# A change to a kernel

A Trainium2 kernel in raw Bass. Each change is traced through the code before it is run; then its result is given, and at the end why.

## The inputs

From the reference program:

~~~python
kernel_name = 'mk_macaron_d1_jaxref_r8_032874'
_drawn_inputs = setup_inputs
def setup_inputs(seed: int=0):
    np.random.seed(seed)
    _w = jnp.asarray
    def _L0_attn_setup():
        import jax, jax.numpy as jnp
        import numpy as np
        BATCH, SEQ, D_MODEL, N_HEADS, D_HEAD = (2, 256, 256, 16, 128)
        ATTN_SCALE = np.sqrt(D_HEAD).astype(np.float32)
        IGNORE = jnp.float32(-100000.0)
        key = jax.random.key(seed)
        ks = jax.random.split(key, 5)
        init = 1.0 / np.sqrt(D_MODEL)
        return {'x': jax.random.normal(ks[0], (BATCH, SEQ, D_MODEL), jnp.float32), 'W_Q': jax.random.normal(ks[1], (N_HEADS, D_MODEL, D_HEAD), jnp.float32) * init, 'W_K': jax.random.normal(ks[2], (N_HEADS, D_MODEL, D_HEAD), jnp.float32) * init, 'W_V': jax.random.normal(ks[3], (N_HEADS, D_MODEL, D_HEAD), jnp.float32) * init, 'W_O': jax.random.normal(ks[4], (N_HEADS, D_HEAD, D_MODEL), jnp.float32) * init, 'b_Q': jnp.zeros((N_HEADS, D_HEAD), jnp.float32), 'b_K': jnp.zeros((N_HEADS, D_HEAD), jnp.float32), 'b_V': jnp.zeros((N_HEADS, D_HEAD), jnp.float32), 'b_O': jnp.zeros((D_MODEL,), jnp.float32)}
    _L0_attn_in = _L0_attn_setup()
    def _L0_ffn_setup():
        import jax, jax.numpy as jnp
        import numpy as np
        H = 256
        E = 8
        TOP_K = 2
        I_MOE = 176
        I_SH = 704
        BS, NT = (2, 64)
        key = jax.random.key(seed)
        ks = jax.random.split(key, 7)
        s = lambda d: (1.0 / np.sqrt(d)).astype(np.float32)
        return {'hidden_states': jax.random.normal(ks[0], (BS, NT, H), jnp.float32), 'gate_w': jax.random.normal(ks[1], (E, H), jnp.float32) * s(H), 'w1': jax.random.normal(ks[2], (E, 2 * I_MOE, H), jnp.float32) * s(H), 'w2': jax.random.normal(ks[3], (E, H, I_MOE), jnp.float32) * s(I_MOE), 'shared_gate_up_w': jax.random.normal(ks[4], (2 * I_SH, H), jnp.float32) * s(H), 'shared_down_w': jax.random.normal(ks[5], (H, I_SH), jnp.float32) * s(I_SH), 'shared_gate_w': jax.random.normal(ks[6], (1, H), jnp.float32) * s(H)}
    _L0_ffn_in = _L0_ffn_setup()
    _d = {'L0_attn_x': _L0_attn_in['x'], 'L0_attn_W_Q': _L0_attn_in['W_Q'], 'L0_attn_W_K': _L0_attn_in['W_K'], 'L0_attn_W_V': _L0_attn_in['W_V'], 'L0_attn_W_O': _L0_attn_in['W_O'], 'L0_attn_b_Q': _L0_attn_in['b_Q'], 'L0_attn_b_K': _L0_attn_in['b_K'], 'L0_attn_b_V': _L0_attn_in['b_V'], 'L0_attn_b_O': _L0_attn_in['b_O'], 'L0_ffn_gate_w': _L0_ffn_in['gate_w'], 'L0_ffn_w1': _L0_ffn_in['w1'], 'L0_ffn_w2': _L0_ffn_in['w2'], 'L0_ffn_shared_gate_up_w': _L0_ffn_in['shared_gate_up_w'], 'L0_ffn_shared_down_w': _L0_ffn_in['shared_down_w'], 'L0_ffn_shared_gate_w': _L0_ffn_in['shared_gate_w']}
    _x0 = _d['L0_attn_x']
    _d['L0_attn_x'] = jax.random.normal(jax.random.fold_in(jax.random.key(seed), 1), (4, 256, 256), dtype=_x0.dtype)
    del _x0
    return _d
def setup_inputs(seed=0):
    import zlib
    import numpy as np
    out = dict(_drawn_inputs(seed))
    spreads = {'L0_attn_b_Q': (0.0, 0.1),
     'L0_attn_b_K': (0.0, 0.1),
     'L0_attn_b_V': (0.0, 0.1),
     'L0_attn_b_O': (0.0, 0.1)}
    factors = {}
    for name, (base, spread) in spreads.items():
        noise = np.random.default_rng([zlib.crc32(name.encode()), seed]).standard_normal(out[name].shape)
        drawn = base * np.exp(spread * noise) if base else spread * noise
        out[name] = jnp.asarray(drawn.astype(out[name].dtype))
    for name, factor in factors.items():
        out[name] = (out[name] * factor).astype(out[name].dtype)
    return out
~~~

## The kernel

This version passes the check below. Parts that the changes do not touch are left out, as marked.

~~~python
import numpy as np
import concourse.bass as bass
from concourse import mybir
from contextlib import ExitStack
FP32 = mybir.dt.float32
FP32R = mybir.dt.float32r
BF16 = mybir.dt.bfloat16
I32 = mybir.dt.int32
ALU = mybir.AluOpType
ACT = mybir.ActivationFunctionType
AX = mybir.AxisListType
P = 128
BATCH, SEQ, D = 4, 256, 256
TOK = BATCH * SEQ
NT = TOK // P
KD = D // P
HALF = 512
NE = 8
TOP_K = 2
IM = 176
IC = IM // 2
ISH = 704
SC = -(-ISH // P)
LASTW = ISH - (SC - 1) * P
assert 2 * LASTW == P
CH = 2 * KD * P
WGU = 2 * KD * ISH
STW = 3 * D
NG = NE + 1
# ... lines 30 to 47 stand in the diff
C_ID = 0
C_DESC = C_ID + P
C_M128 = C_DESC + NE
C_LT = C_M128 + NT
C_MI = C_LT + NE * NE
# ... lines 53 to 59 stand in the diff
C_ONE = C_U + P
C_COL = C_ONE + P
C_MASK = C_COL + P
C_N = C_MASK + 3 * P
def constants():
    c = np.zeros((P, C_N), np.float32)
    r = np.arange(P)
    c[:, C_ID:C_ID + P] = np.eye(P)
    c[:, C_U:C_U + P] = r[:, None] < r[None, :]
    c[:, C_ONE:C_ONE + P] = 1.0
    diagonal = np.where(r[None, :] <= r[:, None], -BIG, -IGNORE)
# ... lines 71 to 73 left out
    c[:, C_DESC:C_DESC + NE] = NE - np.arange(NE)
    c[:, C_M128:C_M128 + NT] = P * np.arange(NT)
    e = np.arange(NE)
    c[:, C_LT:C_LT + NE * NE] = (e[None, :] < e[:, None]).reshape(-1)
# ... lines 78 to 84 stand in the diff
    return c
def macaron(nc, x_in, consts, wgate, wgu, wd, w1, w2, wqkv, wo, bqkv, bo, out):
    ctx = ExitStack()
    with ctx:
        def sbuf(name, shape, dt=FP32, stack=ctx):
            return stack.enter_context(nc.sbuf_tensor(name, shape, dt))
# ... lines 91 to 97 stand in the diff
        xT_h = sbuf("xT_h", [P, KD, TOK], FP32R)
        xT_l = sbuf("xT_l", [P, KD, TOK], FP32R)
        wg_h = sbuf("wg_h", [P, KD, P], FP32R)
        wg_l = sbuf("wg_l", [P, KD, P], FP32R)
        wgu_h = sbuf("wgu_h", [P, WGU], FP32R)
        wgu_l = sbuf("wgu_l", [P, WGU], FP32R)
        wd_h = sbuf("wd_h", [P, SC, D], FP32R)
        wd_l = sbuf("wd_l", [P, SC, D], FP32R)
        w1_h = sbuf("w1_h", [P, NE, KD, 2 * IM], FP32R)
        w1_l = sbuf("w1_l", [P, NE, KD, 2 * IM], FP32R)
        rank_w = sbuf("rank_w", [P, 2, P], BF16)
        stats = sbuf("stats", [P, NT, 6])
        mv = sbuf("mv", [P, NT, 2])
# ... lines 111 to 118 stand in the diff
        area_l = sbuf("area_l", [P, 2 * NE * D], FP32R)
        assert QKV + 2 * D <= NST * STW and QKV + 2 * TOK + 2 * D <= 2 * NE * D
        w_raw, wo_raw = area[:, 0:QKV], area[:, QKV:QKV + 2 * D]
        bias_all = sbuf("bias_all", [P, 3, NH])
# ... lines 123 to 127 left out
        def attn_w(t, kind):
# ... lines 129 to 133 left out
        def split_matmuls(pe, psum, lhs, rhs, first, last):
            pe.matmul(psum, lhs[0], rhs[0], start=first, stop=False)
            pe.matmul(psum, lhs[0], rhs[1], start=False, stop=False)
            return pe.matmul(psum, lhs[1], rhs[0], start=False, stop=last)
        HT = NT // 2
        def norm_sems(tag):
            return {n: sem(f"{n}_{tag}") for n in ("stats", "mv", "rstd", "xn", "xt", "xth", "xtl")}
        def norm_stats(dve, s, half, loaded=None):
            for j in range(half * HT, (half + 1) * HT):
                if loaded is not None:
                    dve.wait_ge(loaded[j // 2], 16)
                dve.bn_stats(stats[:, j, :], x_res[:, j, :]).then_inc(s["stats"], 1)
# ... lines 146 to 148 left out
        def norm_rstd(pool, s, half):
            js = slice(half * HT, (half + 1) * HT)
            pool.wait_ge(s["mv"], (half + 1) * HT)
            pool.tensor_tensor(rstd[:, js], mv[:, js, 1], cst[:, C_EPS:C_EPS + HT], ALU.add).then_inc(s["rstd"], 1)
            pool.wait_ge(s["rstd"], 2 * half + 1)
            pool.tensor_tensor(rstd[:, js], rstd[:, js], cst[:, C_NH:C_NH + HT], ALU.pow).then_inc(s["rstd"], 1)
        def norm_apply(dve, s, half):
            dve.wait_ge(s["rstd"], 2 * half + 2)
            for j in range(half * HT, (half + 1) * HT):
                dve.tensor_scalar(xn[:, j, :], x_res[:, j, :], mv[:, j, 0:1], rstd[:, j:j + 1],
                                  ALU.subtract, ALU.mult).then_inc(s["xn"], 1)
        def norm_turn(pe, s, half, banks):
            pe.wait_ge(s["xn"], (half + 1) * HT)
            for k in range(KD):
                for j in range(HT):
                    last = pe.transpose(bank[banks[k]][:, j * P:(j + 1) * P],
                                        xn[:, half * HT + j, k * P:(k + 1) * P], ident)
                last.then_inc(s["xt"], 1)
        def norm_high(act, s, half, banks):
            for k in range(KD):
                act.wait_ge(s["xt"], KD * half + k + 1)
                act.activation(xT_h[:, k, half * HALF:(half + 1) * HALF], bank[banks[k]][:, :],
                               ACT.Copy).then_inc(s["xth"], 1)
        def norm_low(dve, s, half, banks):
            cols = slice(half * HALF, (half + 1) * HALF)
            for k in range(KD):
                dve.wait_ge(s["xth"], KD * half + k + 1)
                dve.tensor_tensor(xT_l[:, k, cols], bank[banks[k]][:, :], xT_h[:, k, cols].bitcast(FP32),
                                  ALU.subtract).then_inc(s["xtl"], 1)
        def norm_wait(pe, s, half):
            pe.wait_ge(s["xth"], KD * (half + 1))
            pe.wait_ge(s["xtl"], KD * (half + 1))
        norm1, norm2, norm3 = norm_sems("norm1"), norm_sems("norm2"), norm_sems("norm3")
        def ffn(tag, first, n, after):
            loc = ExitStack()
            with loc:
                def sb(name, shape, dt=FP32):
                    return sbuf(f"{name}_{tag}", shape, dt, loc)
# ... lines 187 to 193 stand in the diff
                rows = sb("rows", [P, 4, D])
                xe, ye = [[rows[:, a + b, :] for b in range(2)] for a in (0, 2)]
                lgT = xe + ye
                xeT_h = [sb(f"xeT_h{b}", [P, KD * P], FP32R) for b in range(2)]
# ... lines 198 to 208 stand in the diff
                heT_l = [sb(f"heT_l{b}", [IC, 2 * P], FP32R) for b in range(2)]
                lg = sb("lg", [P, NT, NG])
                dl = sb("dl", [P, NT, NE])
                sc = sb("sc", [P, NT, NE])
                sel = sb("sel", [P, TOP_K, NT, NE])
                assigned = sb("assigned", [P, NT + 1, NE], BF16)
# ... lines 215 to 228 stand in the diff
                gates_r = sb("gates_r", [P, 2, NT])
                cw2 = sb("cw2", [P, NT])
                if first:
                    s_x = [sem(f"s_x{j}") for j in range(0, NT, 2)]
                    s_cst, s_cst2 = sem("s_cst"), sem("s_cst_later")
                    s_gate_in, s_gh, s_gl = sem("s_gate_in"), sem("s_gate_high"), sem("s_gate_low")
                s_stage = [sem(f"s_stage{b}_{tag}") for b in range(NST)]
                s_wh = sem(f"s_wh_{tag}")
                s_wl = sem(f"s_wl_{tag}")
                s_wlp = sem(f"s_wlp_{tag}")
# ... lines 239 to 249 left out
                s_hot = sem(f"s_hot_{tag}")
                s_inv = sem(f"s_inv_{tag}")
                s_tok = sem(f"s_tok_{tag}")
# ... lines 253 to 255 left out
                s_hh = sem(f"s_hh_{tag}")
                s_hl = sem(f"s_hl_{tag}")
                s_dn = sem(f"s_dn_{tag}")
                s_dnv = sem(f"s_dnv_{tag}")
                s_xe = [sem(f"s_xe{b}_{tag}") for b in range(2)]
# ... lines 261 to 270 left out
                s_ye = sem(f"s_ye_{tag}")
                s_yst = [sem(f"s_yst{b}_{tag}") for b in range(2)]
                s_add = sem(f"s_add_{tag}")
                s_out = None if first else sem("s_out")
                jobs = []
                if first:
                    for c in range(SC - 1):
                        cols = slice(c * CH, (c + 1) * CH if c < SC - 2 else WGU)
                        jobs.append((wgu[:, cols], wgu_h[:, cols], wgu_l[:, cols]))
                    for a in range(0, SC, 3):
                        jobs.append((wd[:, a:a + 3, :], wd_h[:, a:a + 3, :], wd_l[:, a:a + 3, :]))
                    early = len(jobs)
                    for e in range(NE):
                        jobs.append((w1[:, e], w1_h[:, e], w1_l[:, e]))
                else:
# ... lines 286 to 292 stand in the diff
                    if lows(q, False):
                        eng.wait_ge(s_wl, lows(q, False))
                    if lows(q, True):
                        eng.wait_ge(s_wlp, lows(q, True))
                def flat(ap):
                    return ap.rearrange("p a b -> p (a b)") if len(ap.shape) == 3 else ap
                def job_high(act, q):
                    src, high, _ = jobs[q]
                    act.wait_ge(s_stage[q % NST], 16 * (q // NST + 1))
                    rows, cols = flat(high).shape
                    act.activation(flat(high), stage[q % NST][0:rows, 0:cols], ACT.Copy).then_inc(s_wh, 1)
                def job_low(eng, q, done):
                    _, high, low = jobs[q]
                    eng.wait_ge(s_wh, q + 1)
# ... lines 307 to 315 stand in the diff
                def attention_high(act, t):
                    if t == 0:
                        act.wait_ge(s_wraw, 16)
                    cols = slice(t * (QKV // 3), (t + 1) * (QKV // 3))
                    act.activation(area_h[:, cols], w_raw[:, cols], ACT.Copy).then_inc(s_qh, 2)
                def attention_low(dve, t):
                    dve.wait_ge(s_qh, 2 * (t + 1))
                    cols = slice(t * (QKV // 3), (t + 1) * (QKV // 3))
                    ins = dve.tensor_tensor(area_l[:, cols], w_raw[:, cols], area_h[:, cols].bitcast(FP32),
# ... lines 325 to 330 left out
                def _(sp):
                    if first:
                        xv = x_in.rearrange("(j p) d -> p j d", p=P)
                        def load_x(j):
                            sp.dma_start(x_res[:, j:j + 2, :], xv[:, j:j + 2, :]).then_inc(s_x[j // 2], 16)
# ... lines 336 to 342 stand in the diff
                        rows, cols = flat(high).shape
                        sp.dma_start(stage[q % NST][0:rows, 0:cols], flat(src)).then_inc(s_stage[q % NST], 16)
                        if first and q == 0:
                            for j in range(HT, NT, 2):
                                load_x(j)
                            sp.dma_start(cst[:, C_U:C_N], consts[:, C_U:C_N]).then_inc(s_cst2, 16)
                        if q in XN_OUT:
                            j = XN_OUT.index(q) * HT
# ... lines 351 to 368 stand in the diff
                            sp.wait_ge(s_add, TOP_K * (j + 1))
                            sp.wait_ge(s_dnv, j + 1)
                            sp.dma_start(ov[:, j, :], x_res[:, j, :]).then_inc(s_out, 16)
                        sp.wait_ge(s_out, 16 * NT)
                @block.gpsimd
                def _(pool):
                    if first:
# ... lines 376 to 408 stand in the diff
                            job_high(act, q)
                    def logits_out(half):
                        act.wait_ge(s_lgt, half + 1)
                        for a in range(2):
                            act.activation(lgT[2 * half + a][0:NG, :], bank[6][0:NG, a * D:(a + 1) * D],
                                           ACT.Copy).then_inc(s_lgt_sb, 1)
                    def shared_silu(c):
                        act.wait_ge(s_up, c + 1)
                        if c >= 2:
                            act.wait_ge(s_hl, c - 1)
# ... lines 419 to 425 left out
                    def shared_high(c):
                        act.wait_ge(s_hm, c + 1)
                        w = width(c)
                        act.activation(hT_h[0:w, c % SC, :], hs[c % 2][0:w, :], ACT.Copy).then_inc(s_hh, 1)
# ... lines 430 to 504 left out
                def _(dve):
                    steps = [0]
                    def link(ins):
                        steps[0] += 1
                        ins.then_inc(s_route, 1)
                        dve.wait_ge(s_route, steps[0])
# ... lines 511 to 529 left out
                    def shared_mul(c):
# ... lines 531 to 534 left out
                        else:
                            dve.tensor_tensor(hs[c % 2][0:LASTW, :], hs[c % 2][0:LASTW, :],
                                              bank[2 * (c % 2)][0:LASTW, :], ALU.mult).then_inc(s_hm, 1)
                    def shared_low(c):
                        dve.wait_ge(s_hh, c + 1)
                        w = P if c % SC < SC - 1 else LASTW
                        dve.tensor_tensor(hT_l[0:w, c % SC, :], hs[c % 2][0:w, :],
                                          hT_h[0:w, c % SC, :].bitcast(FP32), ALU.subtract).then_inc(s_hl, 1)
                    def shared_out(j):
                        dve.wait_ge(s_dn, j + 1)
                        dve.scalar_tensor_tensor(x_res[:, j, :], bank[6 + j % 2][:, 0:D], gates_r[:, 1, j:j + 1],
                                                 x_res[:, j, :], ALU.mult, ALU.add).then_inc(s_dnv, 1)
                    def slots():
# ... lines 548 to 564 left out
                        dve.tensor_reduce(slot_f[:, :], sel[:, :, :, :].rearrange("p t a b -> p (t a) b"),
                                          op=ALU.add, axis=AX.X).then_inc(s_route, 1)
                        steps[0] += 1
                        dve.wait_ge(s_route, steps[0])
                        dve.tensor_copy(slot_i[:, :], slot_f[:, :]).then_inc(s_slot, 1)
                        dve.wait_ge(s_slot, 1)
                        copies = [P, TOP_K * NT, NM]
                        dve.tensor_scalar(slot_tile[:, :], slot_i[:, :], -P, None, ALU.bitwise_and).then_inc(s_slot, 1)
                        dve.tensor_scalar(slot_row[:, :], slot_i[:, :], P - 1, None, ALU.bitwise_and).then_inc(s_slot, 1)
                        dve.wait_ge(s_slot, 2)
                        link(dve.tensor_tensor(tile_hot[:, :, :], slot_tile[:, :].unsqueeze(2).to_broadcast(copies),
                                               cst[:, C_MP:C_MP + NM].unsqueeze(1).to_broadcast(copies),
# ... lines 577 to 592 stand in the diff
                                               end[0:1, :].unsqueeze(1).to_broadcast([1, NM, NE]), ALU.is_ge))
                        link(dve.tensor_reduce(tile_f[0:1, :], tile_cmp[0:1, :, :], op=ALU.add, axis=AX.X))
                        dve.tensor_scalar(tile_e[0:1, :], tile_f[0:1, :], float(NE - 1), None,
# ... lines 596 to 604 stand in the diff
                        link(dve.reciprocal(gates_r[:, :, :], gates_r[:, :, :]))
                        link(dve.tensor_scalar(gates_r[:, :, :], gates_r[:, :, :], 0.5, None, ALU.mult))
                        link(dve.tensor_tensor(cw2[:, :], gates[:, 0, :], gates_r[:, 0, :], ALU.mult))
                    def lows_of(qs):
                        for q in qs:
                            if q not in by_pool:
                                job_low(dve, q, s_wl)
                    if first:
                        norm_stats(dve, n, 0, s_x)
# ... lines 614 to 620 stand in the diff
                        lows_of(before[1:])
                        dve.wait_ge(s_cst2, 16)
                        dve.tensor_copy(rank_w[:, :, :].rearrange("p a b -> p (a b)"),
                                        cst[:, C_U:C_ONE + P]).then_inc(s_rw, 1)
# ... lines 625 to 628 left out
                    lows_of(late_of[0])
# ... lines 630 to 633 left out
                    route()
                    lows_of(late_of[1])
                    shared_low(1)
                    for c in range(2, SC):
# ... lines 638 to 651 stand in the diff
                        lows_of(late_of[c])
                        shared_low(c)
                    def tile_low(m, b):
                        dve.wait_ge(s_txh, m + 1)
                        dve.tensor_tensor(xeT_l[b][:, :], bank[b][:, 0:KD * P], xeT_h[b][:, :].bitcast(FP32),
# ... lines 657 to 661 left out
                    def inner_mul(m, b):
                        dve.wait_ge(s_es, m + 1)
                        dve.tensor_tensor(he[b][:, :], he[b][:, :], bank[2 + b][:, IM:2 * IM],
                                          ALU.mult).then_inc(s_em, 1)
# ... lines 666 to 668 left out
                    with dve.Fori(0, (NM - 3) // 2) as i:
# ... lines 670 to 674 left out
                    m = NM - 2
                    tile_low(m + 1, 0)
                    inner_mul(m, 1)
                    inner_low(m - 1, 0)
# ... lines 679 to 712 stand in the diff
                @block.tensor
                def _(pe):
                    if first:
                        pe.wait_ge(s_cst, 16)
                        norm_turn(pe, n, 0, (0, 1))
                        norm_wait(pe, n, 0)
                        pe.wait_ge(s_gh, 1)
                        pe.wait_ge(s_gl, 1)
                    def logits(half):
                        if half:
                            pe.wait_ge(s_lgt_sb, 2)
                        toks = slice(half * HALF, (half + 1) * HALF)
                        for k in range(KD):
                            last = split_matmuls(pe, bank[6][:, :], (wg_h[:, k, :], wg_l[:, k, :]),
                                                 (xT_h[:, k, toks], xT_l[:, k, toks]), k == 0, k == KD - 1)
                        last.then_inc(s_lgt, 1)
                    def shared_up(c):
                        half, ch = divmod(c, SC)
                        if c >= 2:
                            pe.wait_ge(s_hm, c - 1)
                        if first and c < SC - 1:
                            pe.wait_ge(s_wh, c + 1)
                            wait_low(pe, c)
                        toks = slice(half * HALF, (half + 1) * HALF)
                        for g in range(2 if ch < SC - 1 else 1):
                            for k in range(KD):
                                at = ch * CH + (g * KD + k) * P
                                last = split_matmuls(pe, bank[2 * (c % 2) + g][:, :],
                                                     (wgu_h[:, at:at + P], wgu_l[:, at:at + P]),
# ... lines 742 to 759 stand in the diff
                    shared_up(1)
                    norm_wait(pe, n, 1)
                    logits(1)
                    pe.wait_ge(s_lgt_sb, 4)
                    for j in range(NT):
                        last = pe.transpose(bank[4][:, j * NG:(j + 1) * NG],
                                            lgT[j // 2][0:NG, (j % 2) * P:(j % 2 + 1) * P],
                                            cst[0:NG, C_ID:C_ID + NG])
                    last.then_inc(s_logits, 1)
                    shared_up(2)
                    pe.wait_ge(s_rw, 2 if first else 1)
# ... lines 771 to 773 left out
                    for j in range(NT):
                        last = pe.matmul(bank[5][:, (j + 1) * NE:(NT + 1) * NE], rank_w[:, 1, :],
                                         assigned[:, j, :].unsqueeze(1).to_broadcast([P, NT - j, NE]),
                                         start=False, stop=j == NT - 1)
                    last.then_inc(s_rank, 1)
# ... lines 779 to 785 stand in the diff
                                                 start=q == 0, stop=q == TOP_K * NT - 1)
                            last.then_inc(s_inv, 1)
                    if first:
                        wait_low(pe, early - 1)
                    shared_down(0)
                    for c in range(SC, SC + AHEAD):
                        shared_up(c)
                    def tile_in(m, q, b):
                        pe.wait_ge(s_xe[b], 16 * (q + 1))
                        for k in range(KD):
                            last = pe.transpose(bank[b][:, k * P:(k + 1) * P], xe[b][:, k * P:(k + 1) * P], ident)
                        last.then_inc(s_tx, 1)
# ... lines 798 to 804 left out
                    def up(m, b):
# ... lines 806 to 808 left out
                        for k in range(KD):
                            part = slice(k * P, (k + 1) * P)
                            last = split_matmuls(pe, bank[2 + b][:, 0:2 * IM],
                                                 (xeT_h[b][:, part], xeT_l[b][:, part]),
                                                 (w1_h[:, e, k, :], w1_l[:, e, k, :]), k == 0, k == KD - 1)
                        last.then_inc(s_eu, 1)
                    def inner_turn(m, b):
                        pe.wait_ge(s_em, m + 1)
                        for c in range(2):
                            last = pe.transpose(bank[4 + b][0:IC, c * P:(c + 1) * P],
                                                he[b][:, c * IC:(c + 1) * IC], ident)
                        last.then_inc(s_th, 1)
                    def down(m, b, guard=True, more=True):
# ... lines 822 to 824 left out
                        if guard:
                            pe.wait_ge(s_ye, m - 1)
                        for c in range(2):
                            part = slice(c * P, (c + 1) * P)
                            last = split_matmuls(pe, bank[6 + b][:, 0:D],
# ... lines 830 to 833 left out
                        last.then_inc(s_ed, 1)
# ... lines 835 to 839 left out
                    pe.wait_ge(s_hm, SC + AHEAD)
# ... lines 841 to 846 left out
                    pe.wait_ge(s_dnv, NT // 2)
# ... lines 848 to 871 left out
                    for c in range(SC + AHEAD, 2 * SC):
                        shared_up(c)
                    pe.wait_ge(s_ye, NM)
                    shared_down(1)
# ... lines 876 to 883 stand in the diff
                def sb(name, shape, dt=FP32):
                    return sbuf(f"{name}_a", shape, dt, loc)
                w_h, zT_h, wo_h = [attn_w(area_h, kind) for kind in "wzo"]
                w_l, zT_l, wo_l = [attn_w(area_l, kind) for kind in "wzo"]
                qk = sb("qk", [P, 2, 2, TOK])
                v = sb("v", [P, NT, 2 * DH])
                bias = sb("bias", [P, 3, 2])
                bo_sb = sb("bo_sb", [P, D])
# ... lines 892 to 927 left out
                BANK = {item: at % 2 for at, item in enumerate(BANKED)}
# ... lines 929 to 937 left out
                def _(sp):
# ... lines 939 to 944 left out
                PIECE = QKV // 6
                zero = cst[:, C_ZERO:C_ZERO + 1]
                @block.gpsimd
                def _(pool):
# ... lines 949 to 952 left out
                    def split_qkv(i, c):
# ... lines 954 to 957 left out
                        cols = slice(c * PIECE, (c + 1) * PIECE)
# ... lines 959 to 961 left out
                        ins = pool.tensor_tensor(w_flat(w_l)[:, cols], w_raw[:, cols],
# ... lines 963 to 989 left out
                def proj_out(item):
                    kind, x = item[0], int(item[1])
                    if kind == "V":
                        return v[:, 2 * x:2 * x + 2, :].rearrange("p a b -> p (a b)")
                    half = "AB".index(kind)
                    return qk[:, x // 2, x % 2, half * HALF:(half + 1) * HALF]
                @block.scalar
                def _(act):
# ... lines 998 to 1020 left out
                    def body(i, order):
                        act.wait_ge(s_bp, i + 1)
                        for item in order:
                            kind, x = item[0], int(item[1])
# ... lines 1025 to 1034 left out
                def _(dve):
# ... lines 1036 to 1042 left out
                    for j in range(NT):
                        last = dve.tensor_tensor(x_res[:, j, :], x_res[:, j, :], bo_sb[:, :], ALU.add)
# ... lines 1045 to 1055 left out
                    def masked(i, u):
# ... lines 1057 to 1062 left out
                        for t, cols in ((0, slice(0, P)), (1, slice(P, 3 * P))):
                            dve.tensor_reduce(mn[:, b, t:t + 1], s[b][:, cols], op=ALU.min,
                                              axis=AX.X).then_inc(s_mn, 1)
# ... lines 1066 to 1069 left out
                    def z_low(i, u):
                        bt, h = unit(u)
                        cols = slice(bt * SEQ, (bt + 1) * SEQ)
# ... lines 1073 to 1076 left out
                    def added(i, bt):
# ... lines 1078 to 1080 left out
                    def body(i, fresh=False):
                        dve.wait_ge(s_bp, i + 1)
                        for item in DVE_ORDER:
                            kind, x = item[0], int(item[1])
# ... lines 1085 to 1106 left out
                def _(pe):
# ... lines 1108 to 1124 left out
                    def proj(i, item, fresh):
                        kind, x = item[0], int(item[1])
                        b = bank[BANK[item]]
                        bank_free(i, item, fresh)
                        if kind == "V":
                            for j in range(2):
                                toks = slice((2 * x + j) * P, (2 * x + j + 1) * P)
                                for k in range(KD):
                                    last = split_matmuls(pe, b[:, j * 2 * DH:(j + 1) * 2 * DH],
                                                         (xT_h[:, k, toks], xT_l[:, k, toks]),
                                                         (w_h[:, 2, k, :], w_l[:, 2, k, :]), k == 0, k == KD - 1)
                        else:
                            t, h, half = x // 2, x % 2, "AB".index(kind)
# ... lines 1138 to 1229 left out
    whole = (SC - 1) * P
# ... lines 1231 to 1261 left out
~~~

## The check

Each version is built for the chip and then run in the instruction-level simulator with its race detector on. The run must end, and the outputs must be finite and agree with the reference within bounds. A version can fail by a data race, a semaphore race, a deadlock, NaN or inf, wrong values, a read of memory that it has not written, or a refusal by the build. The simulator fills memory that was never written with NaN and refuses most reads of bytes that still belong to an earlier tile.

## Change 1, to the kernel above

~~~diff
--- before.py
+++ after.py
@@ -30,18 +30,19 @@
 NH, DH = 16, 128
 NP = NH // 2
 NM = TOP_K * NT + NE - 1
-NORM_AT = 11
 AHEAD = 2
-INV_AT = 3
-ADDS = (0, 0, 0, 0, 2, 6)
-NST = 3
+INV_AT = 4
+ADDS = (0, 0, 0, 0, 1, 1)
+OUT_LAG = 5
+NST = 4
 EPS = 1e-5
 IGNORE = -100000.0
 BIG = 3.0e38
 INV_SCALE = 1.0 / float(np.sqrt(np.float32(DH)))
-POOL_JOBS_FIRST = (1, 3, 5, 7)
+POOL_JOBS_FIRST = (1, 4, 5, 6, 7, 8, 9, 10, 11)
 POOL_JOBS_SECOND = (1, 4)
-CUTS_FIRST = (3, 4, 5, 7, 9, 11, 13, 18)
+POOL_LATE = (13, 15, 17, 19)
+CUTS_FIRST = (3, 4, 6, 8, 10, 12, 19, 21)
 CUTS_SECOND = (0, 1, 2, 4, 5, 6, 7, 8)
 XN_OUT = (1, 3)
 R1 = 8
@@ -53,7 +54,7 @@
 C_MP = C_MI + NM
 C_P = C_MP + NM
 C_J = C_P + 1
-C_EPS = C_J + NT
+C_EPS = C_J + TOP_K * NT
 C_NH = C_EPS + NT
 C_ZERO = C_NH + NT
 C_U = C_ZERO + 1
@@ -78,7 +79,7 @@
     c[:, C_MI:C_MI + NM] = np.arange(NM)
     c[:, C_MP:C_MP + NM] = P * np.arange(NM)
     c[:, C_P] = r
-    c[:, C_J:C_J + NT] = np.arange(NT)
+    c[:, C_J:C_J + TOP_K * NT] = NT + np.arange(TOP_K * NT)
     c[:, C_COL:C_COL + P] = r
     c[:, C_EPS:C_EPS + NT] = EPS
     c[:, C_NH:C_NH + NT] = -0.5
@@ -91,7 +92,7 @@
         def sem(name):
             return ctx.enter_context(nc.semaphore(name))
         xd = nc.dram_tensor("x_normed", (TOK, D), FP32, kind="Internal").ap()
-        yg = nc.dram_tensor("y_by_expert", (NM * P, D), FP32, kind="Internal").ap()
+        yd = nc.dram_tensor("y_by_token", ((1 + TOP_K) * TOK, D), FP32, kind="Internal").ap()
         cst = sbuf("cst", [P, C_N])
         x_res = sbuf("x_res", [P, NT, D])
         xn = sbuf("xn", [P, NT, D])
@@ -111,8 +112,9 @@
         rstd = sbuf("rstd", [P, NT])
         bank = [ctx.enter_context(nc.psum_tensor(f"bank{b}", [P, HALF], FP32)) for b in range(8)]
         ident = cst[:, C_ID:C_ID + P]
-        s_rows = [sem(f"s_rows{b}") for b in range(NT)]
-        rows_in = [0] * NT
+        Y_BUF = (2, 3, 0, 1, 4, 5, 2, 3)
+        s_y = [sem(f"s_y{b}") for b in range(6)]
+        y_in = [0] * 6
         QKV = 3 * KD * 2 * DH
         area = sbuf("area", [P, NST * STW])
         area_h = sbuf("area_h", [P, 2 * NE * D], FP32R)
@@ -187,7 +189,9 @@
                 w2_h = area_h[0:IC, :].rearrange("p (e c d) -> p e c d", e=NE, c=2)
                 w2_l = area_l[0:IC, :].rearrange("p (e c d) -> p e c d", e=NE, c=2)
                 stage = [area[:, b * STW:(b + 1) * STW] for b in range(NST)]
-                wg_raw = sb("wg_raw", [P, KD * P])
+                wg_tile = sb("wg_tile", [P, max(KD * P, TOP_K * NT * NM)])
+                wg_raw = wg_tile[:, 0:KD * P]
+                tile_hot = wg_tile[:, 0:TOP_K * NT * NM].rearrange("p (a b) -> p a b", b=NM)
                 hs = [sb(f"hs{b}", [P, HALF]) for b in range(2)]
                 hT_h = sb("hT_h", [P, SC, HALF], FP32R)
                 hT_l = sb("hT_l", [P, SC, HALF], FP32R)
@@ -198,11 +202,11 @@
                 xeT_l = [sb(f"xeT_l{b}", [P, KD * P], FP32R) for b in range(2)]
                 row_hot = rows[:, :, :].rearrange("p a b -> p (a b)").bitcast(BF16).rearrange("p (a b) -> p a b", b=P)
                 assert row_hot.shape[1] == TOK // P * TOP_K
-                tile_hot = sb("tile_hot", [P, TOP_K * NT, NM])
                 token_hot = sb("token_hot", [P, TOP_K * NT, 2, NM], BF16)
                 slot_row = sb("slot_row", [P, TOP_K * NT], I32)
                 slot_tile = sb("slot_tile", [P, TOP_K * NT], I32)
                 tok_f = sb("tok_f", [P, NM])
+                place = sb("place", [P, NM], I32)
                 tok_i = sb("tok_i", [P, NM], I32)
                 he = [sb(f"he{b}", [P, IM]) for b in range(2)]
                 heT_h = [sb(f"heT_h{b}", [IC, 2 * P], FP32R) for b in range(2)]
@@ -215,14 +219,15 @@
                 best = sb("best", [P, NT])
                 best2 = sb("best2", [P, NT])
                 lead = sb("lead", [P, NT])
-                cmp = sb("cmp", [P, NE, NE])
+                cmp = sc
+                assert NT == NE
                 tiles_of = sb("tiles_of", [P, NE])
                 base = sb("base", [P, NE])
                 end = sb("end", [P, NE])
-                slot = sb("slot", [P, NT, NE])
+                slot = dl
                 slot_f = sb("slot_f", [P, TOP_K * NT])
                 slot_i = sb("slot_i", [P, TOP_K * NT], I32)
-                tile_cmp = sb("tile_cmp", [1, NM, NE])
+                tile_cmp = wg_tile[0:1, 0:NM * NE].rearrange("p (a b) -> p a b", b=NE)
                 tile_f = sb("tile_f", [1, NM])
                 tile_e = sb("tile_e", [1, NM], I32)
                 gates = sb("gates", [P, 2, NT])
@@ -286,7 +291,7 @@
                     early = 0
                 for e in range(NE):
                     jobs.append((w2[:, e], w2_h[:, e], w2_l[:, e]))
-                by_pool = set(POOL_JOBS_FIRST if first else POOL_JOBS_SECOND)
+                by_pool = set(POOL_JOBS_FIRST + POOL_LATE if first else POOL_JOBS_SECOND)
                 def lows(q, pool_side):
                     return sum((r in by_pool) == pool_side for r in range(q + 1))
                 def wait_low(eng, q):
@@ -307,9 +312,11 @@
                     rows, cols = flat(high).shape
                     eng.tensor_tensor(flat(low), stage[q % NST][0:rows, 0:cols], flat(high).bitcast(FP32),
                                       ALU.subtract).then_inc(done, 1)
-                ring = [(HT + g) % NT if g < NT else HT + g % HT for g in range(TOP_K * NT)]
-                def gathered(g):
-                    return 16 * (rows_in[ring[g]] + 1 + ring[:g].count(ring[g]))
+                def y_buf(j):
+                    b = Y_BUF[j]
+                    return xn[:, 2 * b:2 * b + 2, :] if b < 4 else rows[:, 2 * (b - 4):2 * (b - 4) + 2, :]
+                def y_count(j):
+                    return 16 * (y_in[Y_BUF[j]] + 1 + Y_BUF[:j].count(Y_BUF[j]))
                 cuts = CUTS_FIRST if first else CUTS_SECOND
                 before = range(0, cuts[0])
                 late_of = [range(a, b) for a, b in zip(cuts, cuts[1:] + (len(jobs),))]
@@ -336,7 +343,7 @@
                         load_x(0)
                         sp.dma_start(cst[:, 0:C_U], consts[:, 0:C_U]).then_inc(s_cst, 16)
                         load_x(2)
-                        sp.dma_start(wg_raw[:, :], wgate).then_inc(s_gate_in, 16)
+                        sp.dma_start(wg_raw, wgate).then_inc(s_gate_in, 16)
                     for q, (src, high, _) in enumerate(jobs):
                         if q >= NST:
                             wait_low(sp, q - NST)
@@ -351,18 +358,18 @@
                             sp.wait_ge(n["xn"], j + HT)
                             sp.dma_start(xd.rearrange("(j p) d -> p j d", p=P)[:, j:j + HT, :],
                                          xn[:, j:j + HT, :]).then_inc(s_xd, 16)
-                    def store(m, b):
-                        sp.wait_ge(s_ye, m + 1)
-                        sp.dma_start(yg[bass.ds(m * P, P), :], ye[b][:, :]).then_inc(s_yst[b], 16)
-                    with sp.Fori(0, (NM - 1) // 2) as i:
-                        for b in range(2):
-                            store(2 * i + b, b)
-                    store(NM - 1, 0)
                     if after:
                         wait_low(sp, len(jobs) - 1)
                         sp.dma_start(w_raw, wqkv[0]).then_inc(s_wraw, 16)
                         sp.dma_start(bias_all[:, :, :], bqkv).then_inc(s_b, 16)
                         sp.dma_start(wo_raw, wo[0]).then_inc(s_woraw, 16)
+                    sp.wait_ge(s_yst[0], 16 * ((NM + 1) // 2))
+                    sp.wait_ge(s_yst[1], 16 * (NM // 2))
+                    for j in range(NT):
+                        if Y_BUF[j] in Y_BUF[:j]:
+                            sp.wait_ge(s_add, TOP_K * (Y_BUF.index(Y_BUF[j]) + 1))
+                        sp.dma_start(y_buf(j), yd.rearrange("(t j p) d -> j p t d", t=1 + TOP_K, p=P)[j, :, 1:, :]
+                                     ).then_inc(s_y[Y_BUF[j]], 16)
                     if not first:
                         ov = out.rearrange("(j p) d -> p j d", p=P)
                         for j in range(NT):
@@ -376,33 +383,37 @@
                         pool.wait_ge(s_cst, 16)
                         norm_rstd(pool, n, 0)
                     norm_rstd(pool, n, 1)
-                    for q in sorted(by_pool):
+                    late_lows = POOL_LATE if first else ()
+                    for q in sorted(by_pool - set(late_lows)):
                         job_low(pool, q, s_wlp)
                     pool.wait_ge(s_xd, 32)
                     pool.wait_ge(s_tok, 1)
-                    for m in range(NM):
+                    def gather(m):
                         if m >= 2:
                             pool.wait_ge(s_tx, m - 1)
                         pool.indirect_dma_start(
-                            xe[m % 2][:, :], None, xd,
+                            xe[m % 2], None, xd,
                             bass.IndirectOffsetOnAxis(ap=tok_i[:, m:m + 1], axis=0)).then_inc(s_xe[m % 2], 16)
-                    pool.wait_ge(s_yst[0], 16 * ((NM + 1) // 2))
-                    pool.wait_ge(s_yst[1], 16 * (NM // 2))
-                    for g in range(TOP_K * NT):
-                        if after and g == NORM_AT:
-                            norm_rstd(pool, after, 0)
-                        j, t = divmod(g, TOP_K)
-                        if ring[g] in ring[:g]:
-                            pool.wait_ge(s_add, g - ring[:g][::-1].index(ring[g]))
-                        col = t * NT + j
+                    def scatter(m):
+                        pool.wait_ge(s_ye, m + 1)
                         pool.indirect_dma_start(
-                            xn[:, ring[g], :], None, yg,
-                            bass.IndirectOffsetOnAxis(ap=slot_i[:, col:col + 1], axis=0)).then_inc(s_rows[ring[g]], 16)
+                            yd, bass.IndirectOffsetOnAxis(ap=place[:, m:m + 1], axis=0),
+                            ye[m % 2], None).then_inc(s_yst[m % 2], 16)
+                    for m in range(NM + OUT_LAG):
+                        if m == 2:
+                            for q in late_lows:
+                                job_low(pool, q, s_wlp)
+                        if m < NM:
+                            gather(m)
+                        if m >= OUT_LAG:
+                            scatter(m - OUT_LAG)
+                    if after:
+                        norm_rstd(pool, after, 0)
                 @block.scalar
                 def _(act):
                     if first:
                         act.wait_ge(s_gate_in, 16)
-                        act.activation(flat(wg_h[:, :, :]), wg_raw[:, :], ACT.Copy).then_inc(s_gh, 1)
+                        act.activation(flat(wg_h[:, :, :]), wg_raw, ACT.Copy).then_inc(s_gh, 1)
                         job_high(act, 0)
                         norm_high(act, n, 0, (0, 1))
                         for q in before[1:]:
@@ -577,16 +588,16 @@
                                                ALU.is_equal))
                         dve.tensor_scalar(token_hot[:, :, 0, :], tile_hot[:, :, :], cst[:, C_P:C_P + 1], None,
                                           ALU.mult).then_inc(s_hot, 1)
-                        for t in range(TOP_K):
-                            cols = slice(t * NT, (t + 1) * NT)
-                            dve.tensor_tensor(token_hot[:, cols, 1, :], tile_hot[:, cols, :],
-                                              cst[:, C_J:C_J + NT].unsqueeze(2).to_broadcast([P, NT, NM]),
-                                              ALU.mult).then_inc(s_hot, 1)
+                        dve.tensor_tensor(token_hot[:, :, 1, :], tile_hot[:, :, :],
+                                          cst[:, C_J:C_J + TOP_K * NT].unsqueeze(2).to_broadcast(copies),
+                                          ALU.mult).then_inc(s_hot, 1)
+                    def rows_of_slots():
                         dve.wait_ge(s_slot, 3)
                         copies = [P, TOP_K * NT, P]
                         dve.tensor_tensor(row_hot, slot_row[:, :].unsqueeze(2).to_broadcast(copies),
                                           cst[:, C_COL:C_COL + P].unsqueeze(1).to_broadcast(copies),
                                           ALU.is_equal).then_inc(s_hot, 1)
+                        dve.wait_ge(s_hot, 2)
                         link(dve.tensor_tensor(end[:, :], base[:, :], tiles_of[:, :], ALU.add))
                         link(dve.tensor_tensor(tile_cmp[0:1, :, :],
                                                cst[0:1, C_MI:C_MI + NM].unsqueeze(2).to_broadcast([1, NM, NE]),
@@ -596,9 +607,12 @@
                                           ALU.min).then_inc(s_expert, 1)
                     def tokens():
                         dve.wait_ge(s_inv, 1)
-                        link(dve.tensor_copy(tok_f[:, :], bank[5][:, 0:NM]))
-                        dve.scalar_tensor_tensor(tok_i[:, :], bank[5][:, NM:2 * NM], float(P), tok_f[:, :],
-                                                 ALU.mult, ALU.add).then_inc(s_tok, 1)
+                        code = bank[5][:, NM:2 * NM]
+                        link(dve.tensor_scalar(tok_f[:, :], code, 0.0, cst[:, C_P:C_P + 1], ALU.is_equal, ALU.mult))
+                        link(dve.tensor_tensor(tok_f[:, :], bank[5][:, 0:NM], tok_f[:, :], ALU.add))
+                        link(dve.scalar_tensor_tensor(place[:, :], code, float(P), tok_f[:, :], ALU.mult, ALU.add))
+                        dve.tensor_scalar(tok_i[:, :], place[:, :], TOK - 1, None,
+                                          ALU.bitwise_and).then_inc(s_tok, 1)
                     def weights():
                         dve.wait_ge(s_exp, 2)
                         link(dve.tensor_scalar(gates_r[:, :, :], gates[:, :, :], 1.0, None, ALU.add))
@@ -614,7 +628,7 @@
                         norm_apply(dve, n, 0)
                         norm_stats(dve, n, 1, s_x)
                         dve.wait_ge(s_gh, 1)
-                        dve.tensor_tensor(flat(wg_l[:, :, :]), wg_raw[:, :], flat(wg_h[:, :, :]).bitcast(FP32),
+                        dve.tensor_tensor(flat(wg_l[:, :, :]), wg_raw, flat(wg_h[:, :, :]).bitcast(FP32),
                                           ALU.subtract).then_inc(s_gl, 1)
                         lows_of(before[0:1])
                         norm_low(dve, n, 0, (0, 1))
@@ -638,14 +652,17 @@
                         shared_mul(c)
                         if c == 2:
                             slots()
-                        if c == INV_AT + 1:
+                        if c == 3:
+                            rows_of_slots()
+                        if c == INV_AT:
                             tokens()
                         if c < SC - 1:
                             lows_of(late_of[c])
                         shared_low(c)
                     weights()
                     for j in range(NT // 2):
-                        lows_of(late_of[SC - 1][4 * j:4 * j + 4])
+                        some = -(-len(late_of[SC - 1]) // (NT // 2))
+                        lows_of(late_of[SC - 1][some * j:some * (j + 1)])
                         shared_out(j)
                     for c in range(SC, SC + AHEAD):
                         shared_mul(c)
@@ -679,34 +696,39 @@
                     inner_mul(m + 1, 0)
                     inner_low(m, 1)
                     inner_low(m + 1, 0)
-                    def add(g):
-                        j, t = divmod(g, TOP_K)
-                        dve.wait_ge(s_rows[ring[g]], gathered(g))
-                        if g:
-                            dve.wait_ge(s_add, g)
-                        w = gates_r[:, 0, j:j + 1] if t == 0 else cw2[:, j:j + 1]
-                        dve.scalar_tensor_tensor(x_res[:, j, :], xn[:, ring[g], :], w, x_res[:, j, :],
-                                                 ALU.mult, ALU.add).then_inc(s_add, 1)
+                    def add(j):
+                        dve.wait_ge(s_y[Y_BUF[j]], y_count(j))
+                        for t in range(TOP_K):
+                            g = TOP_K * j + t
+                            if g:
+                                dve.wait_ge(s_add, g)
+                            w = gates_r[:, 0, j:j + 1] if t == 0 else cw2[:, j:j + 1]
+                            dve.scalar_tensor_tensor(x_res[:, j, :], y_buf(j)[:, t, :], w, x_res[:, j, :],
+                                                     ALU.mult, ALU.add).then_inc(s_add, 1)
                     dve.wait_ge(s_dnv, NT // 2)
-                    g = 0
-                    for c, count in zip(range(SC + AHEAD, 2 * SC), ADDS[len(ADDS) - SC + AHEAD:]):
+                    added = 0
+                    for c in range(SC + AHEAD, 2 * SC):
                         shared_mul(c)
                         shared_low(c)
                         if after and c >= 2 * SC - 3:
                             attention_low(dve, c - (2 * SC - 3))
-                        for _ in range(count):
-                            add(g)
-                            g += 1
+                        for _ in range(ADDS[c - SC]):
+                            add(added)
+                            added += 1
+                    for j in range(added, NT // 2):
+                        add(j)
+                        if j == NT // 2 - 2:
+                            shared_out(NT // 2)
+                            shared_out(NT // 2 + 1)
                     if after:
                         dve.wait_ge(s_add, NT)
                         norm_stats(dve, after, 0)
-                    for j, count in zip(range(NT // 2, NT), (2, 2, 2, 2)):
-                        for _ in range(count):
-                            add(g)
-                            g += 1
-                        dve.wait_ge(s_add, g)
+                    for j in (NT - 2, NT - 1):
                         shared_out(j)
-                        if after and j == NT // 2 + 1:
+                    dve.wait_ge(s_dnv, NT)
+                    for j in range(NT // 2, NT):
+                        add(j)
+                        if after and j == NT // 2:
                             norm_apply(dve, after, 0)
                     if after:
                         norm_low(dve, after, 0, (4, 5))
@@ -742,18 +764,23 @@
                                                      (xT_h[:, k, toks], xT_l[:, k, toks]), k == 0, k == KD - 1)
                         last.then_inc(s_up, 1)
                     def shared_down(half):
-                        pe.wait_ge(s_hh, SC * (half + 1))
-                        pe.wait_ge(s_hl, SC * (half + 1))
-                        for j in range(4 * half, 4 * half + 4):
-                            if j % 4 >= 2:
-                                pe.wait_ge(s_dnv, j - 1)
-                            toks = slice((j % 4) * P, (j % 4 + 1) * P)
-                            for c in range(SC):
-                                w = P if c < SC - 1 else LASTW
-                                last = split_matmuls(pe, bank[6 + j % 2][:, 0:D],
-                                                     (hT_h[0:w, c, toks], hT_l[0:w, c, toks]),
-                                                     (wd_h[0:w, c, :], wd_l[0:w, c, :]), c == 0, c == SC - 1)
-                            last.then_inc(s_dn, 1)
+                        for j0 in (4 * half, 4 * half + 2):
+                            for cs in (range(SC - 1), range(SC - 1, SC)):
+                                for j in (j0, j0 + 1):
+                                    if j % 4 >= 2 and cs[0] == 0:
+                                        pe.wait_ge(s_dnv, j - 1)
+                                    toks = slice((j % 4) * P, (j % 4 + 1) * P)
+                                    for c in cs:
+                                        if j == 4 * half:
+                                            pe.wait_ge(s_hh, SC * half + c + 1)
+                                            pe.wait_ge(s_hl, SC * half + c + 1)
+                                        w = P if c < SC - 1 else LASTW
+                                        last = split_matmuls(pe, bank[6 + j % 2][:, 0:D],
+                                                             (hT_h[0:w, c, toks], hT_l[0:w, c, toks]),
+                                                             (wd_h[0:w, c, :], wd_l[0:w, c, :]),
+                                                             c == 0, c == SC - 1)
+                                    if c == SC - 1:
+                                        last.then_inc(s_dn, 1)
                     logits(0)
                     shared_up(0)
                     norm_turn(pe, n, 1, (4, 5))
@@ -779,7 +806,7 @@
                     for c in range(3, SC):
                         shared_up(c)
                         if c == INV_AT:
-                            pe.wait_ge(s_hot, TOP_K + 2)
+                            pe.wait_ge(s_hot, 3)
                             for q in range(TOP_K * NT):
                                 last = pe.matmul(bank[5][:, 0:2 * NM], row_hot[:, q, :],
                                                  token_hot[:, q, :, :].rearrange("p a b -> p (a b)"),
@@ -876,8 +903,8 @@
                     if after:
                         norm_turn(pe, after, 0, (4, 5))
                 block_ctx.close()
-                for g in range(TOP_K * NT):
-                    rows_in[ring[g]] += 1
+                for b in Y_BUF:
+                    y_in[b] += 1
         def attention():
             loc = ExitStack()
             with loc:
~~~

### Trace

1. Hunks in order (NT=8, NM=23, SC=6, TOK=1024).
- Constants: `INV_AT=4`, `ADDS`, `OUT_LAG=5`, `NST=4`, pool jobs, `POOL_LATE`, cuts.
- `C_J` widened to 16 columns holding 8..23.
- `yg` replaced by `yd`, 3072 rows.
- `s_rows` replaced by `s_y[0..5]` and `Y_BUF`.
- `wg_raw`, `tile_hot`, `tile_cmp` share `wg_tile`; `cmp=sc`, `slot=dl`; new `place`.
- `by_pool` gains the late jobs; `y_buf` and `y_count` are new.
- SP: stores removed, eight loads from `yd` added after the `s_yst` waits.
- Pool: gathers interleaved with scatters into `yd`; late lows at m=2.
- DVE: two `s_hot` increments in `slots`, then `rows_of_slots` and `tokens`; the `add` and `shared_out` order changes.
- PE: `shared_down` interleaves banks 6 and 7; `s_hot` wait becomes 3.
- `y_in` bookkeeping.

2. SBUF in bytes per partition, printed tensors.
- Global: cst 4224, x_res+xn 16384, xT 16384, wg 2048, wgu 22528, wd 12288, w1 45056, rank_w/stats/mv/rstd 800, area 12288, area_h/l 32768, bias_all 192. Sum 164960.
- FFN: wg_tile 1472, hs 4096, hT 24576, rows 4096, xeT 4096, token_hot 1472, he 1408, heT 4096, small tensors 2524. Sum 47836.
- Total 212796. The Trainium skill, "SBUF — State Buffer", gives about 208 KiB usable, so only a narrow margin remains before padding.
- Lines 123–127 and some of the attention buffers are left out. The printed sum fits, narrowly.

3. Index arithmetic. Column q=t·8+j carries code 8+q, which is exact in bf16. `place = code·128 + tok_f` equals (1+t)·1024 + j·128 + p. For t=1, j=7, p=127 that is 3071, the last row. `place & 1023` gives the token. The load view `[j, :, 1:, :]` reads rows (1+t)·1024+j·128+p, and every token writes both of these. An empty slot has code 0, so `tok_f` = partition index r, `place` = r and `tok_i` = r. Each instruction in `tokens` has one PSUM input and is linked. `place` is written before `s_tok`, which Pool waits for.

4. Aliases on `wg_tile`. `wg_raw` is read by ACT (`s_gh`) and DVE (`s_gl`). PE waits on both before `logits(0)`, and `tile_hot` is written after routing. `tile_cmp` overwrites 184 floats of `tile_hot` on partition 0; the two readers raise `s_hot` to 2, and `dve.wait_ge(s_hot, 2)` precedes the write. The uses of `sc`, `dl`, `cmp` and `slot` in `route` and `slots` are left out.

5. Does `INV_AT=4` deadlock? DVE runs `slots` at c=2, `rows_of_slots` at c=3 (`s_hot`=3), and `tokens` at c=4, waiting on `s_inv`. PE runs `shared_up(4)`, which needs `s_hm`≥3 and lows 0,2,3 (DVE) and 1,4 (Pool). It then waits `s_hot`≥3 and raises `s_inv`. Nothing there depends on `tokens`, so there is no cycle.

6. Weight jobs, first FFN: 23 jobs, `late_of[5]`=12..18, `some`=2. DVE takes 12, 14, 16, 18 around `shared_out(0..3)`. Pool does its jobs in ascending order (…11, then 13, 15, 17, 19), matching the counts in `lows`. Load 17 waits on low 13. That runs after `s_xd`, `s_tok` and gathers 0 and 1, which carry no wait. Load 16 needs low 12, issued before `shared_out(0)`. ACT's placement of `job_high` is left out; the printed chain advances.

7. Pool loop. Trip m issues gather(m) after `s_tx`≥m−1, then scatter(m−5) after `s_ye`≥m−4. Trip 5 is gather(5) and scatter(0); trip 22 is gather(22) and scatter(17); trips 23–27 are scatters 18–22. Reuse of `ye[m%2]` needs scatter(m−2), which sits behind gather(m+3) and hence `tile_in(m+1)`. The printed `down` guard needs only `s_ye`≥m−1, so that transpose is reachable without `ye` of tile m.

8. Do two scatters write the same rows of `yd`? Real rows are unique. Empty slots write row r in 0..127, and the code does not vary that row with m.
- There are 23·128−2048 = 896 empty slots. Eight experts of about 256 assignments use 2 or 3 tiles each, around 20 in total, so the last tiles are wholly empty.
- With 21 or fewer tiles used, scatter(21) and scatter(22) both write rows 0..127. With 22 used, the padded tail of tile 21 overlaps tile 22.
- The only wait in `scatter` is `pool.wait_ge(s_ye, m + 1)`. Scatter(21) signals `s_yst[1]` and scatter(22) signals `s_yst[0]`. Pool's old `s_yst` waits moved to SP, after all scatters.
- ACT's writer of `ye` is left out and unchanged. Buffer reuse ties tile m to tile m−2, of the same parity. The removed `store` wrote disjoint rows `m * P`, so neighbours needed no ordering.
- The Trainium skill, "DMA: Bandwidth & Descriptors", states that a later descriptor on a queue may finish writing before an earlier one, and that only the completion semaphore orders DMAs.

No printed line orders these two DRAM writes. The bytes are never read, but this is a write-after-write conflict.

9. Loads into `y_buf`. They map to j=0 `xn[4:6]`, 1 `xn[6:8]`, 2 `xn[0:2]`, 3 `xn[2:4]`, 4 `rows[0:2]`, 5 `rows[2:4]`, 6 and 7 as 0 and 1. SP first waits `s_yst` 192 and 176 (12 and 11 scatters), which covers the `ye` reads and, through the chain, `xe`, the `xd` stores and the norm transposes. Load 6 waits `s_add`≥2 and load 7 waits `s_add`≥4. `y_count(6)` is 32 in the first FFN and 64 in the second, with one DMA in flight per semaphore. These counts agree.

10. DVE tail. `add(0)` runs at c=10 and `add(1)` at c=11, then `add(2)`, `shared_out(4)`, `shared_out(5)`, `add(3)`. `norm_apply(after, 0)` overwrites `xn[0:4]`, whose readers `add(2)` and `add(3)` are covered by `dve.wait_ge(s_add, NT)`. `add(4..7)` follow `dve.wait_ge(s_dnv, NT)`, which orders the two updates of each `x_res` tile. Pool's `norm_rstd(after, 0)` comes after the last scatter and before anything that needs it.

11. `shared_down`. Tiles j0 and j0+1 accumulate in banks 6 and 7, so neither `start` clears the other's bits. Tile 4·half waits per chunk c=0..4, then c=5, and the other tiles follow on PE. Tiles 2, 3, 6, 7 wait `s_dnv`≥1, 2, 5, 6 before reopening a bank. `s_dn` rises in tile order. `pe.wait_ge(s_ye, NM)` frees the banks for half 1.

12. `w_raw` and `wo_raw` occupy `area[0:2048]` and load after `wait_low(sp, 22)`, whose lows follow every stage read. Moving them ahead of the expert phase is safe on that wait.

13. Weighing. A refusal for space would come first, but the printed sum fits narrowly, so it is only possible. The unordered writes of neighbouring scatters to rows 0..127 of `yd` (step 8) arise on any schedule once padding overlaps, which the slot count makes near certain in the first FFN. The values would stay correct, so a pass depends on the detector not counting that overlap. The forecast is a data race in DRAM between consecutive scatters.

Verdict before the run: it fails with a data race (chance of passing: 38 in 100).

### Result

The version failed with a data race.

~~~text
RaceCondition: Single-core race (core 0)
WRITE(y_by_token) without proper synchronization with prior op WRITE(y_by_token) that updates s_yst0_f0 to 160, but this WRITE only waited on s_yst0_f0 >= 144. Both are SDMA packets (numbered per (queue, engine) ring, over the whole run, in the order their producers registered them): prior is packet #41 on SWDGE queue 0 (qPoolDynamic) engine 14; current is packet #42 on SWDGE queue 0 (qPoolDynamic) engine 14: same ring (engine 14), but no packet from #41 up to (not including) #42 carries DMB or WB, and a bit on the later packet itself orders nothing before it. Remedy: DMB or WB on the earlier  [cut]
Prior Instruction I-344 :  PL DMACopy out=[dt.float32@y_by_token_set:[[256, 3072], [1, 256]]] in=[dt.float32@rows_f0_set+512:[[1024, 128], [1, 256]], dt.int32@place_f0_set+18:[[23, 128], [1, 1]], R[Pool_last_index_342]] queue=qPoolDynamic mode=Copy oob_is_err=True cce_op=AluOpType.bypass single_packet=False ant_dge_precooked=False  update:S[s_yst0_f0]+=16
Current Instruction I-348 :  PL DMACopy out=[dt.float32@y_by_token_set:[[256, 3072], [1, 256]]] in=[dt.float32@rows_f0_set+768:[[1024, 128], [1, 256]], dt.int32@place_f0_set+19:[[23, 128], [1, 1]], R[Pool_last_index_346]] queue=qPoolDynamic mode=Copy oob_is_err=True cce_op=AluOpType.bypass single_packet=False ant_dge_precooked=False  update:S[s_yst1_f0]+=16
~~~

## Trying a fix

Step 8 found it: tiles 18 and 19 (`place_f0_set+18`, `+19`) write shared padding rows; prior scatter(18) raises `s_yst0_f0` to 160, but scatter(19) is ordered only after 144. Before issuing, `scatter` must wait for its predecessor's full count; this covers every pair in both FFNs.

~~~diff
--- before.py
+++ after.py
@@ -396,4 +396,6 @@
                             bass.IndirectOffsetOnAxis(ap=tok_i[:, m:m + 1], axis=0)).then_inc(s_xe[m % 2], 16)
                     def scatter(m):
+                        if m:
+                            pool.wait_ge(s_yst[(m - 1) % 2], 16 * ((m - 1) // 2 + 1))
                         pool.wait_ge(s_ye, m + 1)
                         pool.indirect_dma_start(
~~~

Scatter(19) now waits for `s_yst[0]` at 160, exactly scatter(18)'s completed count; by induction all earlier scatters have landed too. The next increment of either awaited semaphore is issued by Pool after the wait, and the awaited DMA is already issued, so neither a new semaphore race nor a cycle should arise. No space is added. The remaining risk is a second fault hidden in the left-out alias uses or the tail. Chance of passing: 80 in 100.

The patched version passed the check.

The pass confirms step 8: with each scatter waiting for the one before it, the check finds no race, and no second fault shows (not run on a chip). The fault is cured by order. The wait gives up overlap between scatters, also where their real rows are disjoint, and holds Pool's later gathers behind it. Another place to mend is `tokens`, where padding rows could depend on the tile. A separate block of 128 rows for each of the 23 tiles needs 2944 rows, while `yd` has only 1024 below the real rows, so `yd` would have to grow.

## Why change 1 failed

The Trainium skill, "DMA: Bandwidth & Descriptors", gives the rule: writes on one queue may finish out of order, and the completion semaphore is the author's ordering. Before the change `store` was equally unordered between neighbours, but its rows `m * P` were disjoint. By the code only the checker objects: the load `[j, :, 1:, :]` never reads rows 0..127 (chip not run).

The trace in hindsight. Step 8 decided it with the right cause; its example pair was 21 and 22, while the message reports 18 and 19. Step 3 is false in "Each instruction in `tokens` has one PSUM input and is linked": three do, but the fourth reads `place` from SBUF and increments `s_tok`. The result settles step 2's space doubt, since the build accepted the version, and step 13's doubt: the detector counts unread overlaps. Steps 2, 4, 6 and 7 rested partly on left-out lines; step 8 inferred ACT's `ye` wait, which the 144 supports, and guessed the tile count. No second fault was named, and the patched version showed none.

To carry over. When disjoint stores become indirect scatters, compute the destination row of empty slots and check whether it varies per DMA. Scatters that share a dump row without a completion wait or an explicit drain between them are unordered writes, even on one queue and even if the row is never read.
